# A change to a kernel

A Trainium2 kernel in raw Bass. Each change is traced through the code before it is run; then its result is given, and at the end why.

## The inputs

From the reference program:

~~~python
kernel_name = 'mk_macaron_d1_jaxref_r4_9a4957'
~~~

The reference program's inputs, by name, type and shape:

~~~text
L0_attn_x: float32 [4, 1024, 256]
L0_attn_ln_w: float32 [256]
L0_attn_ln_b: float32 [256]
L0_attn_W_in: float32 [256, 1120]
L0_attn_conv_w: float32 [4, 1, 544]
L0_attn_conv_b: float32 [544]
L0_attn_A_log: float32 [64]
L0_attn_Dp: float32 [64]
L0_attn_dt_bias: float32 [64]
L0_attn_rms_w: float32 [512]
L0_attn_W_out: float32 [512, 256]
L0_ffn_router_w: float32 [8, 256]
L0_ffn_w1: float32 [8, 256, 512]
L0_ffn_w2: float32 [8, 512, 256]
~~~

## The kernel

This version passes the check below. Parts that the changes do not touch are left out, as marked.

~~~python
import math
from contextlib import ExitStack
import concourse.bass as bass
from concourse import mybir
F32, F16, U8 = mybir.dt.float32, mybir.dt.float16, mybir.dt.uint8
U32, I32 = mybir.dt.uint32, mybir.dt.int32
ALU = mybir.AluOpType
ACT = mybir.ActivationFunctionType
AX = mybir.AxisListType
ds = bass.ds
P = 128
B, T, D = 4, 1024, 256
E, HID = 8, 512
QT = P // B
NT = B * T // P
KD, KH = D // P, HID // P
HT = NT // 2
UNIT = 64
CAP = UNIT * P
NS = 48
WSCALE = 64.0
WN = E * KD * HID
STEP = 2 * KD * HID
AT = 16512
EPS = 1e-5
DI, DS_, DC, NH = 512, 16, 4, 64
HP = DI // NH
NB = DI // P
C_ID, C_HALF, C_QM, C_IOTA, C_ECAP, C_TAB, C_OCT, C_TOK, C_PAD, C_UNIT = range(10)
GT_, NG = 4, 8
HG = NG // 2
PACK = 8
PHASES = (((4, 24), (6, 8), (8, 39)), ((3, 16), (5, 16), (6, 8), (8, 31)))
OLD = (4, 5)
TILES = (2 * NT * P + E * (P - 1)) // P
LT = -(-TILES // PACK) * PACK
# ... lines 37 to 41 left out
def first_tile(r, i):
    return sum(n for _, n in PHASES[r][:i])
def last_first(r):
    return first_tile(r, len(PHASES[r]) - 1)
def phase_of(r, s):
    return max(i for i in range(len(PHASES[r])) if first_tile(r, i) <= s)
def phase_no(r, i):
    return sum(len(phases) for phases in PHASES[:r]) + i
def settled(r):
    i = [groups for groups, _ in PHASES[r]].index(OLD[r]) + 1
    left = 2 * OLD[r] * GT_ + E - 1 - first_tile(r, i)
    for _, n in PHASES[r][i:-1]:
        left -= min(max(left - E, 0), n)
    return last_first(r) + left
XIN, YB, HB = 8, 3, 3
ROW = 2 * D + 6
SPARE = TILES - 2 * NT
NTAKE = 4
NIDX, NYL = 20, 8
NSTAGE = 8
XTH_FREE = 2 * (NSTAGE + 3)
ARENA, LAKE = 8984, 8952
CLAMP = -110.0
DOWN = 2.0 ** -20
ASCALE = 128.0
A_LOG_MAX = 88.0
# ... lines 68 to 71 left out
C_W = [P, P, QT, E, E, NS, NS, 2 * (NT + 1), LT, E + 1]
C_OFF = [sum(C_W[:i]) for i in range(len(C_W) + 1)]
V_LNW, V_LNB, V_CW, V_CB, V_RMS, V_DTB, V_DP, V_AL = range(8)
V_W = [KD, KD, (NB + 1) * DC, NB + 1, NB, NH, NB, NH]
V_OFF = [sum(V_W[:i]) for i in range(len(V_W) + 1)]
def number(r, s):
    return r * TILES + s
def slot_of(r, s):
    return r * LT + s
TILE_AT = {slot_of(r, s): (r, s) for r in range(2) for s in range(TILES)}
def before(ring, r, s):
    m = slot_of(r, s) - ring
    while m >= 0 and m not in TILE_AT:
        m -= ring
    return TILE_AT.get(m)
def takes(r, s):
    return sum(1 for m in TILE_AT if m % NTAKE == 0 and m <= slot_of(r, s))
UNITS = 1024
class Chain:
    def __init__(self, eng, sem):
        self.eng, self.sem, self.n = eng, sem, 0
    def link(self, ins):
        self.n += 1
        ins.then_inc(self.sem, 1)
        self.eng.wait_ge(self.sem, self.n)
def build(nc, a, out):
    with ExitStack() as ctx:
        def sb(name, shape, dt=F32):
            return ctx.enter_context(nc.sbuf_tensor(name, shape, dt))
        def sem(name):
            return ctx.enter_context(nc.semaphore(name))
        banks = [ctx.enter_context(nc.psum_tensor(f"bank{i}", [P, 512], F32)) for i in range(6)]
        two_banks = ctx.enter_context(nc.psum_tensor("bank67", [P, 1024], F32))
# ... lines 105 to 109 left out
        X = sb("X", [P, NT * D])
# ... lines 111 to 113 left out
        def const(i, n=None):
            return cst[:, C_OFF[i]:C_OFF[i] + (n or C_W[i])]
# ... lines 116 to 121 left out
        disp = nc.dram_tensor("disp", (E * CAP + SPARE * P, ROW), F16, kind="Internal").ap()
        turned_y = nc.dram_tensor("turned_y", (2 * P, DI), F32, kind="Internal").ap()
        ychosen = nc.dram_tensor("ychosen", (2 * NT * P + 2 * P * LT, D), F32, kind="Internal").ap()
# ... lines 125 to 127 left out
        def carve(cols, dt=F32, rows=P, of=arena):
            n = cols * (1 if dt != F16 else 0) or cols // 2
            at, used[0] = used[0], used[0] + n
            assert used[0] <= (ARENA if of is arena else LAKE), used[0]
            v = of[0:rows, at:at + n]
            return v if dt == F32 else v.bitcast(dt)
# ... lines 134 to 194 left out
        R = carve(NH * QT)
        bd = carve(NH * B * HP)
        GT = carve(DI)
# ... lines 198 to 202 left out
        U = [carve((NB + 1) * B * (QT + DC - 1), of=lake) for p in range(2)]
# ... lines 204 to 212 left out
        G = carve(DI, of=lake)
# ... lines 214 to 244 left out
        def S(name):
            if name not in s:
                s[name] = sem(name)
            return s[name]
        def hold(eng, name):
            eng.sem_inc(S(f"held_{name}"), 1)
        def until(routing, label):
            for at in routing:
                if at == label:
                    return
        def Xk(k):
            return X[:, ds(k * D, D)] if not isinstance(k, int) else X[:, k * D:(k + 1) * D]
        def tail(t):
            return t[:, 2 * D:ROW].bitcast(F32)
        def row(t, k, n):
            return t[:, ds(k * n, n)]
        xv = a["x"].rearrange("b (k t) d -> k b t d", t=QT)
        ov = out.rearrange("b (k t) d -> k b t d", t=QT)
        NCHUNK = E
# ... lines 264 to 267 left out
            def groups_of_x(first, n):
                for g in range(first, first + n):
                    for b in range(B):
                        sp.dma_start(X[b * QT:(b + 1) * QT, g * GT_ * D:(g + 1) * GT_ * D].rearrange("t (k d) -> t k d", d=D),
                                     a["x"][b].rearrange("(k t) d -> t k d", t=QT)[:, g * GT_:(g + 1) * GT_, :])\
                            .then_inc(S(f"x_in{g}"), 16)
# ... lines 274 to 286 left out
        def weight_part(k):
            n, j = k // 2, k % 2
            w, at = (w1, w2)[n // NCHUNK], (n % NCHUNK) * 1024 + j * 512
            return n, w["h"][:, at:at + 512], w["l"][:, at:at + 512], stage[n % NSTAGE][:, j * 512:(j + 1) * 512]
        def split_high(act, k):
            n, hi, lo, raw = weight_part(k)
            act.wait_ge(S(f"stage_in{n % NSTAGE}"), 16 * (n // NSTAGE + 1))
            act.activation(hi, raw, ACT.Copy, scale=WSCALE).then_inc(S("high_done"), 1)
        def split_low(dve, k):
            n, hi, lo, raw = weight_part(k)
            dve.wait_ge(S("high_done"), k + 1)
            m = dve.scalar_tensor_tensor(out=lo, in0=raw, scalar=WSCALE, in1=hi, op0=ALU.mult, op1=ALU.subtract)
            m.then_inc(S("stage_used"), 1)
        def pair(g, h):
            return 2 * g + h
        def route_dve(dve, r, chain):
# ... lines 303 to 309 left out
            def start_count():
                dve.tensor_copy(counted[0][:, :], const(C_ECAP)).then_inc(S("counted"), 1)
            def stats(g):
                if r == 0:
                    dve.wait_ge(S(f"x_in{g}"), 16 * B)
                else:
                    dve.wait_ge(S("m_xout"), 16 * GT_ * (g + 1))
                for j in range(GT_):
                    m = dve.bn_stats(st[:, j * 6:(j + 1) * 6], Xk(g * GT_ + j))
                chain.link(m)
                for j in range(GT_):
                    m = dve.bn_aggr(row(mv, g * GT_ + j, 2), st[:, j * 6:(j + 1) * 6])
                chain.link(m)
                v = mv[:, :].rearrange("p (k two) -> p k two", two=2)[:, g * GT_:(g + 1) * GT_, 1]
                dve.tensor_scalar(row(var, g, GT_), v, EPS, None, ALU.add).then_inc(S("var"), 1)
            def norm(g):
                dve.wait_ge(S("rstd"), g0 + g + 1)
                for h in range(2):
# ... lines 328 to 453 left out
            dve.memset(taken[:, :], 0.0)
            stats(0)
            stats(1)
            yield ("stats", 1)
            if r:
                dve.wait_ge(S("m_intra"), NT)
            norm(0)
            low(0)
            for g in range(NG):
                ahead = g == 0 or (r == 0 and g == HG)
                if g + 2 < (NG if r else HG + 2):
                    stats(g + 2)
                    yield ("stats", g + 2)
                if g + 1 < NG and not (r == 0 and g == HG):
                    norm(g + 1)
                    yield ("norm", g + 1)
                choose(g)
                yield ("choose", g)
                if r == 0 and g == HG:
                    norm(g + 1)
                if ahead:
                    place_rows(g)
# ... lines 476 to 489 left out
                if r == 0 and g == HG:
# ... lines 491 to 493 left out
                    for late in range(HG + 2, NG):
                        stats(late)
                    yield ("stats", NG - 1)
                for i, (groups, _) in enumerate(PHASES[r]):
                    if groups == g + 1:
# ... lines 499 to 527 left out
            def ratio(g):
                act.wait_ge(S("dm"), g0 + g + 1)
                act.activation(ed[g % 2][:, :], dm[g % 2][:, :], ACT.Exp, scale=1.0 / WSCALE).then_inc(S("ed"), 1)
# ... lines 531 to 612 left out
            def power_of(g):
                pool.wait_ge(S("var"), g0 + g + 1)
                hold(pool, "pool")
                pool.tensor_tensor(row(rstd, g, GT_), row(var, g, GT_), row(mhalf, g, GT_), ALU.pow).then_inc(S("rstd"), 1)
            def spare():
                hold(pool, "pool")
                for i in range(SPARE):
                    pool.dma_start(disp[E * CAP + i * P:E * CAP + (i + 1) * P, :], zrow[:, :]).then_inc(S("spare"), 16)
# ... lines 621 to 642 left out
                                            drow[g % HG][:, j * ROW:(j + 1) * ROW], None).then_inc(S(f"scat_{g % HG}"), 16)
                    yield ("sent", g, i)
                if r == 0 and g == HG:
                    for late in range(HG + 2, NG):
                        power_of(late)
                    yield ("power", NG - 1)
        def pads(eng, r, experts):
            eng.wait_ge(S("zrow_set"), 2)
            eng.wait_ge(S("pad"), r + 1)
            for e in experts:
                at = eng.value_load(padi[0:1, e:e + 1], min_val=0, max_val=(E - 1) * CAP + NT * P)
                eng.dma_start(disp[ds(at, P), :], zrow[:, :]).then_inc(S("padded"), 16)
        def sent(eng, r, groups):
            for j in range(HG):
                uses = len(range(j, r * NG + groups, HG))
                if uses:
                    eng.wait_ge(S(f"scat_{j}"), 16 * 2 * GT_ * uses)
        def padded(eng, r):
            eng.wait_ge(S("padded"), 16 * E * (r + 1))
            eng.wait_ge(S("spare"), 16 * SPARE)
        COMBINE_AT, LOAD_AT, STORE_AT = 53, 57, 58
        EARLY = TILES - COMBINE_AT
        assert EARLY <= OLD[1] * GT_ and LOAD_AT >= settled(1)
        def first_row(eng, words, r, s):
            if s % 2 == 0 or not words:
                words[0] = eng.value_load(tabi[0:1, s // 2:s // 2 + 1], min_val=0, max_val=UNITS ** 2 - 1)
            unit = words[0] >> (UNITS.bit_length() - 1) if s % 2 else words[0] & (UNITS - 1)
            reg = eng.alloc_register(f"row_{eng.engine.name}_{r}_{s}")
            eng.reg_add(reg, eng.to_reg(eng.snap(unit * P)), 0)
            return eng.snap(reg, donate=True, min_val=0, max_val=E * CAP + (SPARE - 1) * P)
        def pool_tail(r, s):
            return s >= last_first(r) + XIN
        def rows_in(r, s):
            m = slot_of(r, s)
            return sum(16 if pool_tail(*TILE_AT[j]) else 32 for j in TILE_AT if j <= m and j % XIN == m % XIN)
        def tails_in(r, s):
            b = slot_of(r, s) // NTAKE
            return sum(16 for j in TILE_AT if j // NTAKE <= b and j // NTAKE % 2 == b % 2 and pool_tail(*TILE_AT[j]))
        SP_TURNS = {26: ("weights", "wo"), 28: ("weights", "wz"), 30: ("weights", "wx"), 32: ("weights", "wbc"), 33: ("weights", "wdt"),
                    34: ("weights", None), 50: ("load", 0), 51: ("load", 1), 58: ("load", 2), 66: ("load", 3)}
        def experts_sync(sp, r, turns=()):
            words = {}
            for s in range(TILES):
                i = phase_of(r, s)
                if s == first_tile(r, i):
                    if s == last_first(r):
                        pads(sp, r, range(0, E, 2))
                    sp.wait_ge(S("table"), phase_no(r, i) + 1)
                at = first_row(sp, words, r, s)
                if s == first_tile(r, i):
                    if s == last_first(r):
                        padded(sp, r)
                    sent(sp, r, PHASES[r][i][0])
                    if r == 0 and s == 0:
                        sp.wait_ge(S("stage_used"), XTH_FREE)
                was = before(XIN, r, s)
                if was:
                    sp.wait_ge(S("up"), number(*was) + 1)
                    sp.wait_ge(S("didx"), takes(*was))
                x = slot_of(r, s) % XIN
                sp.dma_start(xTh[x].rearrange("p (c t) -> p c t", t=P), disp[ds(at, P), 0:2 * D], transpose=True)\
                    .then_inc(S(f"xin_{x}"), 16)
                if not pool_tail(r, s):
                    sp.dma_start(xtail[x], disp[ds(at, P), 2 * D:ROW]).then_inc(S(f"xin_{x}"), 16)
                if s in SP_TURNS and r == 0:
                    until(turns, SP_TURNS[s])
                if r and s >= LOAD_AT:
                    if s == LOAD_AT:
                        all_stored(sp, number(r, settled(r)))
                    n = TILES - LOAD_AT
                    for k in range((s - LOAD_AT) * EARLY // n, (s - LOAD_AT + 1) * EARLY // n):
                        combine_load(sp, k)
        POOL_AT = ({3 + 7 * (i // (2 * GT_)) + i % (2 * GT_) * 3 // 4: ("sent", 5 + i // (2 * GT_), i % (2 * GT_)) for i in range(24)},
                   {1: ("power", 6), 10: ("power", 7)} |
                   {5 + i // 2: ("sent", 4, i) for i in range(2 * GT_)} |
                   {12 + i * 2 // 3: ("sent", 5 + i // (2 * GT_), i % (2 * GT_)) for i in range(24)})
        POOL_TURNS = {50: ("choice", 0, 0), 52: ("choice", 0, 1), 54: ("choice", 1, 0), 57: ("shift", 0), 58: ("choice", 1, 1),
                      62: ("choice", 2, 0), 68: ("shift", 1), 71: ("choice", 2, 1)}
        def experts_store(pool, r, routing, turns=()):
            until(routing, ("sent", 3, 2 * GT_ - 1) if r else ("power", NG - 1))
            words = {}
            for s in range(TILES):
                n = number(r, s)
                if s + XIN < TILES and pool_tail(r, s + XIN):
                    if s == last_first(r):
                        pool.wait_ge(S("table"), phase_no(r, len(PHASES[r]) - 1) + 1)
                        padded(pool, r)
                        sent(pool, r, NG)
                    at = first_row(pool, words, r, s + XIN)
                    pool.wait_ge(S("didx"), takes(*before(XIN, r, s + XIN)))
                    hold(pool, "pool")
                    x = slot_of(r, s + XIN) % XIN
                    pool.dma_start(xtail[x], disp[ds(at, P), 2 * D:ROW])\
                        .then_inc(S(f"tail_in{slot_of(r, s + XIN) // NTAKE % 2}"), 16)
                pool.wait_ge(S("didx"), takes(r, s))
                pool.wait_ge(S("ysb"), n + 1)
                hold(pool, "pool")
                place = slot_of(r, s) % NIDX
                pool.indirect_dma_start(ychosen, bass.IndirectOffsetOnAxis(ap=didx[:, place:place + 1], axis=0),
                                        ysb[n % YB][:, :], None).then_inc(S(f"yst_{n % YB}"), 16)
                if s in POOL_AT[r]:
                    until(routing, POOL_AT[r][s])
                if s in POOL_TURNS and r == 0:
                    until(turns, POOL_TURNS[s])
        PE_AT = ({0: ("logits", 5), 3: ("ranks", 5), 4: ("turned", 6), 5: ("logits", 6), 10: ("ranks", 6), 11: ("turned", 7),
                  12: ("logits", 7), 15: ("ranks", 7)},
                 {3: ("ranks", 4), 4: ("turned", 5), 5: ("logits", 5), 10: ("ranks", 5), 11: ("turned", 6), 12: ("logits", 6),
                  16: ("ranks", 6), 17: ("turned", 7), 18: ("logits", 7), 21: ("ranks", 7)})
        PE_TURNS = {60: ("turned_norm", 0), 63: ("projected", 0), 69: ("sums", 0), 73: ("turned_norm", 1), 76: ("projected", 1)}
        def experts_pe(pe, r, routing, turns=()):
            until(routing, ("logits", 4) if r else ("turned", 5))
            words = {}
            base = {}
            def expert(s):
                i = phase_of(r, s)
                if s == first_tile(r, i):
                    pe.wait_ge(S("table"), phase_no(r, i) + 1)
                    if s == 0:
                        pe.wait_ge(S("stage_used"), 2 * NCHUNK)
                if s % PACK == 0:
                    words[0] = pe.value_load(octi[0:1, s // PACK:s // PACK + 1], min_val=0, max_val=E ** PACK - 1)
                e = (words[0] >> (3 * (s % PACK))) & (E - 1)
                base[s] = pe.to_reg(pe.snap(e * STEP, min_val=0, max_val=(E - 1) * STEP))
            def places(s, offsets, at):
                regs = [pe.alloc_register(f"w_{r}_{s}_{at}_{o}") for o in offsets]
                for reg, o in zip(regs, offsets):
                    pe.reg_add(reg, base[s], at + o)
                return {o: pe.snap(reg, donate=True, min_val=at + o, max_val=at + o + (E - 1) * STEP,
                                   guaranteed_mod_val=0, out_of_modulus=2) - at for reg, o in zip(regs, offsets)}
            def chunk(where, o, n):
                return weights[:, ds(where[o], 2 * n)].bitcast(F16)
            def up(s):
                n, at = number(r, s), slot_of(r, s) % XIN
                pe.wait_ge(S(f"xin_{at}"), rows_in(r, s))
                if n >= 2:
                    pe.wait_ge(S("hr"), n - 1)
                x = xTh[at]
                where = places(s, [2 * (i * WN + c * HID + m * P) for m in range(KH) for c in range(KD) for i in range(2)],
                               AT + 2 * (P - 1))
                for m in range(KH):
                    o = up_ps(n)[:, m * P:(m + 1) * P]
                    for c in range(KD):
                        hi, lo = x[:, c * P:(c + 1) * P], x[:, (KD + c) * P:(KD + c + 1) * P]
                        for n_, (w, v) in enumerate((("h", hi), ("h", lo), ("l", hi))):
                            mm = pe.matmul(o, chunk(where, 2 * ("hl".index(w) * WN + c * HID + m * P), P), v,
                                           start=c == 0 and n_ == 0, stop=c == KD - 1 and n_ == 2)
                mm.then_inc(S("up"), 1)
            def down(s):
                n = number(r, s)
                pe.wait_ge(S("hl"), n + 1)
                if n >= 2:
                    pe.wait_ge(S("ysb"), n - 1)
                where = places(s, [2 * ((2 + i) * WN + c * D) for c in range(KH) for i in range(2)], AT)
                for c in range(KH):
                    hi, lo = hh[n % HB][:, c * P:(c + 1) * P], hl[n % HB][:, c * P:(c + 1) * P]
                    for n_, (x, w) in enumerate(((hi, "h"), (hi, "l"), (lo, "h"))):
                        mm = pe.matmul(down_ps(n), x, chunk(where, 2 * ((2 + "hl".index(w)) * WN + c * D), D),
                                       start=c == 0 and n_ == 0, stop=c == KH - 1 and n_ == 2)
                mm.then_inc(S("down"), 1)
            for s in range(TILES + 3):
                if s < TILES:
                    expert(s)
                if 1 <= s <= TILES:
                    up(s - 1)
                if s >= 3:
                    down(s - 3)
                if s - 1 in PE_AT[r]:
                    until(routing, PE_AT[r][s - 1])
                if s - 1 in PE_TURNS and r == 0:
                    until(turns, PE_TURNS[s - 1])
        def up_ps(n):
            return banks[6 + n % 2]
        def down_ps(n):
            return banks[4 + n % 2][:, 0:D]
        ACT_AT = ({1: ("rows", 6), 2: ("ratio", 5), 4: ("turned", 6), 8: ("rows", 7), 9: ("ratio", 6), 11: ("turned", 7),
                   14: ("ratio", 7)},
                  {1: ("rows", 5), 2: ("ratio", 4), 4: ("turned", 5), 9: ("rows", 6), 10: ("ratio", 5), 11: ("turned", 6),
                   15: ("rows", 7), 16: ("ratio", 6), 17: ("turned", 7), 20: ("ratio", 7)})
        PADS_AT = (20, 28)
        ACT_TURNS = {44: ("setup",), 50: ("choices", 0), 52: ("choices", 1), 59: ("shifted", 0), 61: ("normed", 0), 64: ("factors", 0),
                     65: ("channels", 0), 67: ("high", 0), 70: ("sums", 0), 73: ("shifted", 1), 75: ("normed", 1), 77: ("tanh", 0)}
        def experts_act(act, r, routing, turns=()):
            until(routing, ("turned", 4) if r else ("turned", 5))
            def relu(s):
                n = number(r, s)
                if n == 0:
                    act.wait_ge(S("stage_used"), 4 * NCHUNK)
                act.wait_ge(S("up"), n + 1)
                if n >= 2:
                    act.wait_ge(S("hq"), n - 1)
                act.activation(hr[n % 2][:, :], up_ps(n)[:, :], ACT.Relu, scale=1.0 / WSCALE).then_inc(S("hr"), 1)
                act.wait_ge(S("hr"), n + 1)
                if n >= HB:
                    act.wait_ge(S("down"), n - HB + 1)
                act.activation(hh[n % HB][:, :], hr[n % 2][:, :], ACT.Square).then_inc(S("hh"), 1)
            def yout(s):
                n = number(r, s)
                act.wait_ge(S("down"), n + 1)
                if n >= YB:
                    act.wait_ge(S(f"yst_{n % YB}"), 16 * (n // YB))
                act.activation(ysb[n % YB][:, :], down_ps(n), ACT.Copy).then_inc(S("ysb"), 1)
            for s in range(TILES + 2):
                if s < TILES:
                    relu(s)
                if s >= 2:
                    yout(s - 2)
                if s in ACT_AT[r]:
                    until(routing, ACT_AT[r][s])
                if s in ACT_TURNS and r == 0:
                    until(turns, ACT_TURNS[s])
                if PADS_AT[r] <= s < PADS_AT[r] + E // 2:
                    pads(act, r, [2 * (s - PADS_AT[r]) + 1])
                if r and s >= STORE_AT and (s - STORE_AT) % GT_ == 0:
                    store_rows(act, (s - STORE_AT) // GT_)
        DVE_AT = ({0: ("stats", NG - 1), 1: ("choose", 5), 2: ("low", 6), 4: ("place", 5), 5: ("table", 1, 0), 6: ("table", 1, 2),
                   7: ("norm", 7), 8: ("choose", 6), 9: ("low", 7), 11: ("place", 6), 13: ("choose", 7), 16: ("place", 7),
                   17: ("table", 2, 0), 18: ("table", 2, 1), 19: ("table", 2, 2), 20: None},
                  {0: ("norm", 5), 1: ("choose", 4), 2: ("low", 5), 4: ("place", 4), 5: ("table", 1, 0), 6: ("table", 1, 2),
                   8: ("choose", 5), 9: ("low", 6), 11: ("place", 5), 12: ("table", 2, 0), 13: ("table", 2, 2), 14: ("choose", 6),
                   15: ("low", 7), 17: ("place", 6), 19: ("choose", 7), 22: ("place", 7), 24: ("table", 3, 0), 25: ("table", 3, 1),
                   26: ("table", 3, 2), 27: None})
        DVE_TURNS = {42: ("setup",), 55: ("stats", 0), 59: ("norm", 0), 66: ("steps", 0), 68: ("stats", 1), 71: ("norm", 1),
                     72: ("conv", 0, 0), 73: ("conv", 0, 1), 74: ("conv", 0, 2)}
        def experts_dve(dve, r, routing, chain, turns=()):
            def take(s0):
                w = min(NTAKE, TILES - s0)
                if pool_tail(r, s0):
                    dve.wait_ge(S(f"tail_in{slot_of(r, s0) // NTAKE % 2}"), tails_in(r, s0))
                for s in range(s0, s0 + w):
                    if not pool_tail(r, s):
                        dve.wait_ge(S(f"xin_{slot_of(r, s) % XIN}"), rows_in(r, s))
                    was = before(NIDX, r, s)
                    if was:
                        n = number(*was)
                        dve.wait_ge(S(f"yst_{n % YB}"), 16 * (n // YB + 1))
                m = slot_of(r, s0)
                x = tails.rearrange("p (s c) -> p s c", c=3)[:, m % XIN:m % XIN + w]
                pl = place[m // NTAKE % 2]
                other, at, pad = pl[:, 0:w], pl[:, NTAKE:NTAKE + w], pl[:, 2 * NTAKE:2 * NTAKE + w]
                chain.link(dve.tensor_tensor(other, x[:, :, 2], tabe[:, s0:s0 + w], ALU.not_equal))
                chain.link(dve.tensor_tensor(at, x[:, :, 0], other, ALU.add))
                chain.link(dve.tensor_tensor(pad, x[:, :, 1], const(C_PAD)[:, s0:s0 + w], ALU.mult))
                dve.tensor_tensor(didx[:, m % NIDX:m % NIDX + w], at, pad, ALU.add).then_inc(S("didx"), 1)
            def low(n):
                dve.wait_ge(S("hr"), n + 1)
                if n >= 2:
                    dve.wait_ge(S("hl"), n - 1)
                dve.tensor_tensor(hq[n % 2][:, :], hr[n % 2][:, :], hr[n % 2][:, :], ALU.mult).then_inc(S("hq"), 1)
                dve.wait_ge(S("hq"), n + 1)
                dve.wait_ge(S("hh"), n + 1)
                if n >= HB:
                    dve.wait_ge(S("down"), n - HB + 1)
                dve.tensor_tensor(hl[n % HB][:, :], hq[n % 2][:, :], hh[n % HB][:, :], ALU.subtract).then_inc(S("hl"), 1)
            until(routing, ("place", 3) if r else ("split",))
            for s in range(TILES):
                low(number(r, s))
                if s % NTAKE == 1:
                    take(s - 1)
                if s in DVE_AT[r]:
                    until(routing, DVE_AT[r][s])
                if s in DVE_TURNS and r == 0:
                    until(turns, DVE_TURNS[s])
                if r and s >= COMBINE_AT:
                    combine(dve, s - COMBINE_AT)
        def chosen(k):
            return ychosen[ds(k * (2 * P), 2 * P), :].rearrange("(p j) d -> p (j d)", j=2)
        def all_stored(eng, tiles):
            for p in range(YB):
                eng.wait_ge(S(f"yst_{p}"), 16 * len(range(p, tiles, YB)))
        def combine_load(sp, k):
            if k >= NYL:
                sp.wait_ge(S("yl_used"), k - NYL + 1)
            sp.dma_start(yl[k % NYL], chosen(k)).then_inc(S(f"yl_{k % NYL}"), 16)
        def combine_sync(sp):
            all_stored(sp, 2 * TILES)
            for k in range(EARLY, NT):
                combine_load(sp, k)
        def combine(dve, k):
            y = yl[k % NYL]
            dve.wait_ge(S(f"yl_{k % NYL}"), 16 * (k // NYL + 1))
            dve.scalar_tensor_tensor(out=Xk(k), in0=y[:, 0:D], scalar=row(wts, 2 * k, 1), in1=Xk(k),
                                     op0=ALU.mult, op1=ALU.add).then_inc(S("xhalf"), 1)
            dve.wait_ge(S("xhalf"), k + 1)
            dve.scalar_tensor_tensor(out=Xk(k), in0=y[:, D:2 * D], scalar=row(wts, 2 * k + 1, 1), in1=Xk(k),
                                     op0=ALU.mult, op1=ALU.add).then_inc(S("yl_used"), 1)
        def combine_dve(dve):
            for k in range(EARLY, NT):
                combine(dve, k)
        def store_rows(act, g):
            n = NT // 8
            act.wait_ge(S("yl_used"), n * (g + 1))
            for b in range(B):
                act.dma_start(out[b].rearrange("(k t) d -> t k d", t=QT)[:, g * n:(g + 1) * n, :],
                              X[b * QT:(b + 1) * QT, g * n * D:(g + 1) * n * D].rearrange("t (k d) -> t k d", d=D))\
                    .then_inc(S("stored"), 16)
        def store_out(act):
            for g in range(len(range(STORE_AT, TILES + 2, GT_)), 8):
                store_rows(act, g)
            act.wait_ge(S("stored"), 16 * B * 8)
        def vc(i, j=0, n=None):
            return vec[:, V_OFF[i] + j:V_OFF[i] + j + (n or V_W[i])]
        def heads(ap, n):
            return ap.unsqueeze(2).to_broadcast([ap.shape[0], NH, n])
        def by_head(ap):
            return ap.rearrange("p (h e) -> p h e", h=NH)
        def taps(p, lo, n):
            return U[p][:, :].rearrange("p (j b t) -> p j b t", b=B, t=QT + DC - 1)[:, :, :, lo:lo + n]
        def mamba_load(sp):
            sp.dma_start(vec[:, :], a["vectors"]).then_inc(S("m_in"), 16)
            for t, name in ((wo, "wo"), (wz, "wz"), (wx, "wx"), (wbc, "wbc"), (wdt, "wdt")):
                yield ("weights", name)
                sp.dma_start(t[:, :].rearrange("p (c n) -> p c n", n=a[name].shape[1]),
                             a[name].rearrange("(c p) n -> p c n", p=P)).then_inc(S("m_in"), 16)
        def after(eng, name, count):
            if count > 0:
                eng.wait_ge(S(name), count)
        def inside(k):
            return 0 <= k < NT
        NTAP = (DC - 1) * (NB + 1)
        TG = QT // 4
        FIRST, OVER, LAST = -5, -1, NT + 1
# ... lines 964 to 966 left out
        def by_heads(g):
            return R[:, :].rearrange("p (h t) -> p h t", t=QT)[:, :, g * TG:(g + 1) * TG]
        def mamba_dve(dve, routing, chain):
# ... lines 970 to 985 left out
            for j in range(NB):
                dve.tensor_scalar(diagD[:, j * P:(j + 1) * P], ident, vc(V_DP, j, 1), 0.5, ALU.mult, ALU.mult)\
                    .then_inc(S("m_wo"), 1)
            yield ("setup",)
            dve.wait_ge(S("m_expA"), 1)
            dve.tensor_scalar(negA[:, :], negA[:, :], -1.0, None, ALU.mult).then_inc(S("m_negA"), 1)
            dve.wait_ge(S("m_negA"), 1)
            def stats(k):
                dve.wait_ge(S("m_xsum"), 32 * (k + 1))
                chain.link(dve.bn_stats(ma[:, 0:6], Xk(k)))
                after(dve, "m_shift", 2 * k)
                hold(dve, "dve")
                chain.link(dve.bn_aggr(ma[:, 6:8], ma[:, 0:6]))
                dve.tensor_scalar(ma[:, 8:9], ma[:, 7:8], EPS, None, ALU.add)
                dve.tensor_scalar(ma[:, 9:10], ma[:, 7:8], 1.0 + EPS, EPS * EPS, ALU.mult, ALU.add).then_inc(S("m_va"), 1)
            def norm(k):
                dve.wait_ge(S("m_ra"), k + 1)
                dve.tensor_scalar(xn[:, :], Xk(k), ma[:, 6:7], ma[:, 11:12], ALU.subtract, ALU.mult).then_inc(S("m_xn"), 1)
            def steps(k):
                p = k % 2
                for n, (_, _, c) in enumerate(LOG1P):
# ... lines 1007 to 1012 left out
                                                  op0=ALU.mult, op1=ALU.mult))
                dve.tensor_scalar(a_[:, :], a_[:, :], CLAMP * DOWN, ASCALE / DOWN, ALU.max, ALU.mult).then_inc(S("m_log"), 1)
            def rest_of_log(k):
                p = k % 2
                dve.wait_ge(S("m_log"), k + 1)
                dve.wait_ge(S("m_high"), k + 1)
                dve.tensor_tensor(a16[p][:, NH:2 * NH], a_[:, :], a16[p][:, 0:NH], ALU.subtract).then_inc(S("m_a"), 1)
            def conv(k):
                p = k % 2
                dve.wait_ge(S("m_U"), k + 1)
                dve.wait_ge(S("m_Ub"), k + 1)
                for c in range(DC - 1):
                    for j in range(NB + 1):
                        o = cv[p][:, j * P:(j + 1) * P].rearrange("p (b t) -> p b t", t=QT)
                        if c:
                            dve.wait_ge(S("m_tap"), k * NTAP + ((c - 1) * (NB + 1) + j + 1))
                        dve.scalar_tensor_tensor(out=o, in0=taps(p, c, QT)[:, j], scalar=vc(V_CW, j * DC + c, 1), in1=o,
                                                 op0=ALU.mult, op1=ALU.add).then_inc(S("m_tap"), 1)
                    yield ("conv", k, c)
            def silu(k):
                p = k % 2
                dve.wait_ge(S("m_th"), k + 1)
                dve.scalar_tensor_tensor(out=th[:, :], in0=th[:, :], scalar=1.0, in1=cv[p][:, :],
                                         op0=ALU.add, op1=ALU.mult).then_inc(S("m_si"), 1)
            def masked(k):
                dve.wait_ge(S("m_si"), k + 1)
                dve.tensor_tensor(bc[k % 2][:, :], th[:, NB * P:], const(C_HALF), ALU.mult).then_inc(S("m_g"), 1)
            def pairs(k):
                dve.wait_ge(S("m_cbp"), k + 1)
                dve.tensor_tensor(cb[k % 2][:, :], cb_ps, const(C_QM), ALU.mult).then_inc(S("m_cb"), 1)
            def stepped(k):
                p = k % 2
                dve.wait_ge(S("m_xsp"), k + 1)
                dve.tensor_tensor(by_head(dtx[p][:, :]), by_head(banks[4][:, :]), heads(dt_[p][:, :], HP), ALU.mult)\
                    .then_inc(S("m_dtx"), 1)
            def gate_in(k):
                dve.wait_ge(S("m_tz"), k + 1)
                dve.scalar_tensor_tensor(out=gz[k % 2][:, :], in0=tz[:, :], scalar=1.0, in1=banks[3][:, :],
                                         op0=ALU.add, op1=ALU.mult).then_inc(S("m_gz"), 1)
            def carried(k):
                after(dve, "m_car", 16 * k)
                dve.wait_ge(S("m_inter"), k + 1)
                dve.wait_ge(S("m_ee"), k + 1)
                dve.tensor_tensor(by_head(yc[:, :]), by_head(across), heads(ee[:, 0:NH], HP), ALU.mult)\
                    .then_inc(S("m_yi"), 1)
            def weighted(k):
                dve.wait_ge(S("m_ee"), k + 1)
                dve.wait_ge(S("m_dtx"), k + 1)
                dve.tensor_tensor(by_head(dtxw[:, :]), by_head(dtx[k % 2][:, :]), heads(ee[:, NH:2 * NH], HP), ALU.mult)\
                    .then_inc(S("m_dtxw"), 1)
            def faded(k):
                dve.wait_ge(S("m_inter"), k + 1)
                dve.wait_ge(S("m_ee"), k + 1)
                after(dve, "m_state", 16 * k)
                by_half = Hs[:, :].rearrange("p (h e) -> p h e", e=HP)
                dve.tensor_tensor(by_half, by_half, ee[:, 2 * NH:].unsqueeze(2).to_broadcast([P, NH // 2, HP]), ALU.mult)\
                    .then_inc(S("m_Hd"), 1)
            def decays(k, g):
                dve.wait_ge(S("m_L"), 4 * k + g + 1)
                dve.wait_ge(S("m_cb"), k + 1)
                u = by_heads(g)
                dve.tensor_tensor(u, u, cb[k % 2][:, g * TG:(g + 1) * TG].unsqueeze(1).to_broadcast([P, NH, TG]), ALU.mult)\
                    .then_inc(S("m_M"), 1)
            def gate(k):
                p = k % 2
                dve.wait_ge(S("m_sum"), 16 * (k + 1))
                dve.wait_ge(S("m_gz"), k + 1)
                dve.tensor_tensor(G[:, :], yi[p][:, :], gz[p][:, :], ALU.mult).then_inc(S("m_G"), 1)
            for i in range(FIRST, LAST):
                if inside(i):
                    weighted(i)
                    carried(i)
                    faded(i)
                if inside(i + 1):
                    rest_of_log(i + 1)
                    yield ("rest", i + 1)
                if inside(i + 2):
                    stats(i + 2)
                    yield ("stats", i + 2)
                if inside(i):
                    decays(i, 0)
                    decays(i, 1)
                    decays(i, 2)
                if inside(i - 1):
                    gate(i - 1)
                if inside(i + 2):
                    norm(i + 2)
                    yield ("norm", i + 2)
                if inside(i):
                    decays(i, 3)
                if inside(i + 1):
                    yield from conv(i + 1)
                if i == NT - 1:
                    until(routing, ("stats", 1))
                if inside(i):
                    gate_in(i)
                if inside(i + 1):
                    silu(i + 1)
                    masked(i + 1)
                    yield ("masked", i + 1)
                if inside(i + 2):
                    steps(i + 2)
                    yield ("steps", i + 2)
                if inside(i + 1):
                    stepped(i + 1)
                    pairs(i + 1)
                if i == NT - 1:
                    until(routing, ("place", 0))
        def mamba_pool(pool, routing):
            pool.wait_ge(S("m_in"), 16 * 6)
            pool.memset(taps(1, QT, DC - 1), 0.0).then_inc(S("m_zeroed"), 1)
            def deviation(k):
                pool.wait_ge(S("m_va"), k + 1)
                hold(pool, "pool")
                pool.tensor_tensor(ma[:, 10:12], ma[:, 8:10], mhalf[:, 0:2], ALU.pow).then_inc(S("m_ra"), 1)
            def shift(k):
                after(pool, "m_xm", k)
                pool.wait_ge(S("m_ra"), k + 1)
                hold(pool, "pool")
                pool.tensor_scalar(ma[:, 12:13], ma[:, 10:11], 1.0, None, ALU.add).then_inc(S("m_shift"), 1)
                pool.tensor_scalar(ma[:, 13:14], ma[:, 6:7], ma[:, 10:11], -1.0, ALU.mult, ALU.mult).then_inc(S("m_shift"), 1)
            def rms(k):
                pool.wait_ge(S("m_ss"), k + 1)
                hold(pool, "pool")
                pool.tensor_scalar(mss[:, 1:2], mss[:, 0:1], 1.0 / DI, 4.0 * EPS, ALU.mult, ALU.add)\
                    .then_inc(S("m_ms"), 1)
                pool.wait_ge(S("m_ms"), k + 1)
                after(pool, "m_x", k)
                hold(pool, "pool")
                pool.tensor_tensor(mss[:, 2:3], mss[:, 1:2], mhalf[:, 0:1], ALU.pow).then_inc(S("m_rr"), 1)
            def add_out(k):
                pool.wait_ge(S("m_x"), k + 1)
                pool.wait_ge(S("m_xm"), k + 1)
                pool.dma_start(Xk(k), xo[k % 2][:, :], accum_op=ALU.add).then_inc(S("m_xout"), 16)
            def add_carried(k):
                pool.wait_ge(S("m_yd"), k + 1)
                pool.wait_ge(S("m_yi"), k + 1)
                pool.dma_start(yi[k % 2][:, :], yc[:, :], accum_op=ALU.add).then_inc(S("m_car"), 16)
            def add_state(k):
                pool.wait_ge(S("m_hn"), k + 1)
                pool.wait_ge(S("m_Hd"), k + 1)
                pool.dma_start(Hs[:, :], hn[:, :], accum_op=ALU.add).then_inc(S("m_state"), 16)
            def add_turned(k):
                p = k % 2
                pool.wait_ge(S("m_yw"), 64 * (k + 1))
                pool.wait_ge(S("m_car"), 16 * (k + 1))
                pool.dma_start(yi[p][:, :], turned_y[p * P:(p + 1) * P, :], accum_op=ALU.add).then_inc(S("m_sum"), 16)
            def add_choice(k, j):
                pool.wait_ge(S("m_yg"), 2 * k + j + 1)
                after(pool, "m_xsum", 16 * (2 * k + j))
                pool.dma_start(Xk(k), yg[k % 2][:, j * D:(j + 1) * D], accum_op=ALU.add).then_inc(S("m_xsum"), 16)
            for i in range(FIRST, LAST):
                if inside(i):
                    add_carried(i)
                if inside(i + 2):
                    deviation(i + 2)
                    yield ("deviation", i + 2)
                if inside(i):
                    add_state(i)
                if inside(i + 2):
                    shift(i + 2)
                    yield ("shift", i + 2)
                if inside(i - 1):
                    rms(i - 1)
                if inside(i + 3):
                    add_choice(i + 3, 1)
                    yield ("choice", i + 3, 1)
                if i == OVER:
                    all_stored(pool, TILES)
                    pool.memset(bd[:, :], 0.0).then_inc(S("m_zeroed"), 1)
                if i == NT - 1:
                    until(routing, ("power", 1))
                if inside(i):
                    add_turned(i)
                if inside(i + 4):
                    add_choice(i + 4, 0)
                    yield ("choice", i + 4, 0)
                if i == NT:
                    until(routing, ("sent", 0, 2 * GT_ - 1))
                if inside(i - 1):
                    add_out(i - 1)
        def mamba_sync(sp):
            def load(k):
                after(sp, "m_xsum", 32 * (k - 1))
                sp.dma_start(yg[k % 2][:, :], chosen(k)).then_inc(S(f"yg_{k % 2}"), 16)
            def spread(k):
                if k == 0:
                    sp.wait_ge(S("m_zeroed"), 2)
                sp.wait_ge(S("m_dtx"), k + 1)
                after(sp, "m_intra", k)
                for b in range(B):
                    sp.dma_start(bd[b * QT:(b + 1) * QT, b * DI:(b + 1) * DI], dtx[k % 2][b * QT:(b + 1) * QT, :])\
                        .then_inc(S("m_bd"), 16)
            def move(k):
                p = k % 2
                whole = turned_y[p * P:(p + 1) * P, :]
                after(sp, "m_sum", 16 * (k - 1))
                sp.wait_ge(S("m_y1"), k + 1)
                for j in range(4):
                    sp.dma_start(whole.rearrange("(b t) (j c) -> j t b c", b=B, j=4)[j],
                                 y1[j * QT:(j + 1) * QT, :].rearrange("t (b c) -> t b c", b=B)).then_inc(S("m_yw"), 16)
            yield from mamba_load(sp)
            sp.wait_ge(S("stage_used"), 4 * NCHUNK)
            yield ("weights", None)
            sp.dma_start(upto[:, :], a["upto"]).then_inc(S("m_upto"), 16)
            all_stored(sp, settled(0))
            for i in range(FIRST, LAST):
                if i == OVER:
                    all_stored(sp, TILES)
                if inside(i):
                    move(i)
                if inside(i + 5):
                    load(i + 5)
                    yield ("load", i + 5)
                if inside(i + 1):
                    spread(i + 1)
        def mamba_act(act, routing):
            act.wait_ge(S("m_in"), 16 * 6)
            act.wait_ge(S("m_alog"), 2)
            act.activation(negA[:, :], negA[:, :], ACT.Exp).then_inc(S("m_expA"), 1)
            act.wait_ge(S("table"), len(PHASES[0]))
            for j in range(HG):
                act.wait_ge(S(f"scat_{j}"), 16 * 2 * GT_ * 2)
            yield ("setup",)
            def choices(k):
                p = k % 2
                act.wait_ge(S(f"yg_{p}"), 16 * (k // 2 + 1))
                for j in range(2):
                    act.activation(yg[p][:, j * D:(j + 1) * D], yg[p][:, j * D:(j + 1) * D], ACT.Identity,
                                   scale=row(wts, 2 * k + j, 1)).then_inc(S("m_yg"), 1)
            def sums(k):
                act.wait_ge(S("m_ep"), k + 1)
                after(act, "m_Hd", k)
                act.activation(ee[:, :], sums_ps, ACT.Exp, scale=1.0 / ASCALE).then_inc(S("m_ee"), 1)
            def decays(k, g):
                act.wait_ge(S("m_Lp"), 4 * k + g + 1)
                if g == 0:
                    after(act, "m_intra", k)
                act.activation(by_heads(g), banks[5 - g % 2][:, :].rearrange("p (t h) -> p h t", h=NH), ACT.Exp, scale=1.0 / ASCALE)\
                    .then_inc(S("m_L"), 1)
            def squares(k):
                act.wait_ge(S("m_G"), k + 1)
                act.activation(tz[:, :], G[:, :], ACT.Square, accum_out=mss[:, 0:1]).then_inc(S("m_ss"), 1)
            def turned_gate(k):
                act.wait_ge(S("m_GTp"), k + 1)
                after(act, "m_o", k)
                act.activation(GT[:, :], banks[1][:, :], ACT.Copy).then_inc(S("m_GT"), 1)
            def gate_in(k):
                act.wait_ge(S("m_z"), k + 1)
                after(act, "m_ss", k)
                after(act, "m_gz", k)
                act.activation(tz[:, :], banks[3][:, :], ACT.Tanh, scale=0.5).then_inc(S("m_tz"), 1)
            def shifted(k):
                act.wait_ge(S("m_shift"), 2 * (k + 1))
                act.wait_ge(S("m_xn"), k + 1)
                act.activation(Xk(k), Xk(k), ACT.Identity, scale=ma[:, 12:13], bias=ma[:, 13:14]).then_inc(S("m_xm"), 1)
# ... lines 1269 to 1275 left out
            def out_of_heads(k):
                after(act, "m_yw", 64 * k)
                act.wait_ge(S("m_intra"), k + 1)
                act.activation(y1[:, :].rearrange("t (b r e) -> t r b e", b=B, e=HP),
                               banks[6][:, :].rearrange("t (r b e) -> t r b e", b=B, e=HP), ACT.Copy).then_inc(S("m_y1"), 1)
            def tanh_conv(k):
                act.wait_ge(S("m_tap"), (k + 1) * NTAP)
                after(act, "m_xsp", k)
                after(act, "m_xdp", k)
                after(act, "m_g", k)
                act.activation(th[:, :], cv[k % 2][:, :], ACT.Tanh, scale=0.5).then_inc(S("m_th"), 1)
            def steps(k):
                act.wait_ge(S("m_dtp"), k + 1)
                after(act, "m_a", k)
# ... lines 1290 to 1293 left out
            def factors(k):
                act.wait_ge(S("m_abs"), 2 * k + 2)
                for n, (c, _, _) in enumerate(LOG1P):
                    act.activation(sq[:, n * NH:(n + 1) * NH], e_[:, :], ACT.Square, scale=c, bias=centre[:, n:n + 1])\
                        .then_inc(S("m_e"), 1)
            def last_taps(k):
                p = k % 2
                act.wait_ge(S("m_U"), k) if k else act.wait_ge(S("m_zeroed"), 1)
                after(act, "m_Ub", k)
                after(act, "m_tap", (k - 1) * NTAP)
                act.activation(taps(p, 0, DC - 1), taps(1 - p, QT, DC - 1), ACT.Copy)
# ... lines 1305 to 1322 left out
            def high_log(k):
                act.wait_ge(S("m_log"), k + 1)
                after(act, "m_Lp", 4 * (k - 1))
                act.activation(a16[k % 2][:, 0:NH], a_[:, :], ACT.Copy).then_inc(S("m_high"), 1)
            def spread_c(k):
                act.wait_ge(S("m_g"), k + 1)
                after(act, "m_inter", k - 1)
                act.activation(cm[k % 2][:, :], bc[k % 2][B * DS_:, :], ACT.Copy).then_inc(S("m_cm"), 1)
            def finish(k):
                act.wait_ge(S("m_o"), k + 1)
                act.wait_ge(S("m_rr"), k + 1)
                after(act, "m_xout", 16 * (k - 1))
                act.activation(xo[k % 2][:, :], banks[5][:, 0:D], ACT.Identity, scale=mss[:, 2:3]).then_inc(S("m_x"), 1)
            def skipped(k):
                act.wait_ge(S("m_xdp"), k + 1)
                after(act, "m_G", k - 1)
                act.activation(yi[k % 2][:, :], banks[3][:, :], ACT.Copy).then_inc(S("m_yd"), 1)
            def state(k):
                act.wait_ge(S("m_sp"), k + 1)
                after(act, "m_state", 16 * k)
                act.activation(hn[:, :], banks[7][:, 0:DI // 2], ACT.Copy).then_inc(S("m_hn"), 1)
            def turned_b(k):
                act.wait_ge(S("m_cbp"), k + 1)
                act.wait_ge(S("m_cb"), k + 1)
                act.activation(bt[k % 2][:, :], bt_ps, ACT.Copy).then_inc(S("m_bt"), 1)
            for i in range(FIRST, LAST):
# ... lines 1349 to 1379 left out
                if inside(i + 2):
                    steps(i + 2)
                    factors(i + 2)
                    channels_bc(i + 2)
# ... lines 1384 to 1431 left out
            def decays(k, g):
                p = k % 2
                if g == 0:
                    after(pe, "m_x", k - 1)
                elif g == 1:
                    pe.wait_ge(S("m_dtx"), k + 1)
                else:
                    pe.wait_ge(S("m_L"), 4 * k + g - 1)
                for t in range(g * TG, (g + 1) * TG):
                    o = banks[5 - g % 2][:, (t - g * TG) * NH:(t - g * TG + 1) * NH]
                    for n in range(2):
                        m = pe.matmul(o, upto[:, t * P:(t + 1) * P], a16[p][:, n * NH:(n + 1) * NH], start=n == 0, stop=n == 1)
                m.then_inc(S("m_Lp"), 1)
# ... lines 1445 to 1452 left out
            def gate_in(k):
                pe.wait_ge(S("m_yd"), k + 1)
                proj(banks[3][:, :], wz, DI, 0, k % 2, True).then_inc(S("m_z"), 1)
# ... lines 1456 to 1470 left out
            def turned_norm(k):
                pe.wait_ge(S("m_xn"), k + 1)
                after(pe, "m_ee", k)
                for c in range(KD):
                    m = pe.transpose(banks[0][:, c * P:(c + 1) * P], xn[:, c * P:(c + 1) * P], ident)
                m.then_inc(S("m_xT"), 1)
# ... lines 1477 to 1483 left out
            def project_bc(k):
                pe.wait_ge(S("m_xnT"), k + 1)
                after(pe, "m_Ub", k)
                after(pe, "m_cb", k - 1)
                after(pe, "m_bt", k - 1)
                proj(banks[2][:, 0:P], wbc, P, 0, k % 2, False).then_inc(S("m_bcp"), 1)
# ... lines 1490 to 1529 left out
            def skipped(k):
                after(pe, "m_gz", k)
                for j in range(NB):
                    m = pe.matmul(banks[3][:, j * P:(j + 1) * P], th[:, j * P:(j + 1) * P], diagD[:, j * P:(j + 1) * P],
                                  start=True, stop=True)
                m.then_inc(S("m_xdp"), 1)
# ... lines 1536 to 1571 left out
        def _(sp):
            sync_load(sp)
            turns = mamba_sync(sp)
            experts_sync(sp, 0, turns)
            until(turns, None)
            experts_sync(sp, 1)
            combine_sync(sp)
# ... lines 1579 to 1588 left out
        def _(pool):
            routing = route_pool(pool, 0)
            later = route_pool(pool, 1)
            turns = mamba_pool(pool, later)
            experts_store(pool, 0, routing, turns)
            until(turns, None)
            experts_store(pool, 1, later)
# ... lines 1596 to 1606 left out
        def _(pe):
            routing = route_pe(pe, 0)
            later = route_pe(pe, 1)
            turns = mamba_pe(pe, later)
            experts_pe(pe, 0, routing, turns)
            until(turns, None)
            experts_pe(pe, 1, later)
# ... lines 1614 to 1638 left out
def kernel(**inputs):
# ... lines 1640 to 1644 left out
    W = g["attn_W_in"]
# ... lines 1646 to 1661 left out
    a = {k: nc.dram_tensor(f"in_{k}", v.shape, mybir.dt.from_np(v.dtype), kind="ExternalInput").ap()
         for k, v in arrays.items()}
    out = nc.dram_tensor("out", (B, T, D), F32, kind="ExternalOutput").ap()
# ... lines 1665 to 1668 left out
~~~

## The check

Each version is built for the chip and then run in the instruction-level simulator with its race detector on. The run must end, and the outputs must be finite and agree with the reference within bounds. A version can fail by a data race, a semaphore race, a deadlock, NaN or inf, wrong values, a read of memory that it has not written, or a refusal by the build. The simulator fills memory that was never written with NaN and refuses most reads of bytes that still belong to an earlier tile.

## Change 1, to the kernel above

~~~diff
--- before.py
+++ after.py
@@ -716,8 +716,8 @@
                    {1: ("power", 6), 10: ("power", 7)} |
                    {5 + i // 2: ("sent", 4, i) for i in range(2 * GT_)} |
                    {12 + i * 2 // 3: ("sent", 5 + i // (2 * GT_), i % (2 * GT_)) for i in range(24)})
-        POOL_TURNS = {50: ("choice", 0, 0), 52: ("choice", 0, 1), 54: ("choice", 1, 0), 57: ("shift", 0), 58: ("choice", 1, 1),
-                      62: ("choice", 2, 0), 68: ("shift", 1), 71: ("choice", 2, 1)}
+        POOL_TURNS = {50: ("choice", 0, 0), 52: ("choice", 0, 1), 54: ("choice", 1, 0), 57: ("shift", 0),
+                      62: ("choice", 2, 0), 68: ("deviation", 1), 71: ("choice", 2, 1)}
         def experts_store(pool, r, routing, turns=()):
             until(routing, ("sent", 3, 2 * GT_ - 1) if r else ("power", NG - 1))
             words = {}
@@ -861,7 +861,7 @@
                    8: ("choose", 5), 9: ("low", 6), 11: ("place", 5), 12: ("table", 2, 0), 13: ("table", 2, 2), 14: ("choose", 6),
                    15: ("low", 7), 17: ("place", 6), 19: ("choose", 7), 22: ("place", 7), 24: ("table", 3, 0), 25: ("table", 3, 1),
                    26: ("table", 3, 2), 27: None})
-        DVE_TURNS = {42: ("setup",), 55: ("stats", 0), 59: ("norm", 0), 66: ("steps", 0), 68: ("stats", 1), 71: ("norm", 1),
+        DVE_TURNS = {42: ("setup",), 55: ("stats", 0), 59: ("norm", 0), 64: ("stats", 1), 66: ("steps", 0), 71: ("norm", 1),
                      72: ("conv", 0, 0), 73: ("conv", 0, 1), 74: ("conv", 0, 2)}
         def experts_dve(dve, r, routing, chain, turns=()):
             def take(s0):
@@ -1086,9 +1086,6 @@
                 if inside(i + 1):
                     rest_of_log(i + 1)
                     yield ("rest", i + 1)
-                if inside(i + 2):
-                    stats(i + 2)
-                    yield ("stats", i + 2)
                 if inside(i):
                     decays(i, 0)
                     decays(i, 1)
@@ -1106,6 +1103,9 @@
                     until(routing, ("stats", 1))
                 if inside(i):
                     gate_in(i)
+                if inside(i + 3):
+                    stats(i + 3)
+                    yield ("stats", i + 3)
                 if inside(i + 1):
                     silu(i + 1)
                     masked(i + 1)
@@ -1162,11 +1162,14 @@
                 after(pool, "m_xsum", 16 * (2 * k + j))
                 pool.dma_start(Xk(k), yg[k % 2][:, j * D:(j + 1) * D], accum_op=ALU.add).then_inc(S("m_xsum"), 16)
             for i in range(FIRST, LAST):
-                if inside(i):
-                    add_carried(i)
                 if inside(i + 2):
                     deviation(i + 2)
                     yield ("deviation", i + 2)
+                if inside(i):
+                    add_carried(i)
+                if inside(i + 3):
+                    add_choice(i + 3, 1)
+                    yield ("choice", i + 3, 1)
                 if inside(i):
                     add_state(i)
                 if inside(i + 2):
@@ -1174,9 +1177,6 @@
                     yield ("shift", i + 2)
                 if inside(i - 1):
                     rms(i - 1)
-                if inside(i + 3):
-                    add_choice(i + 3, 1)
-                    yield ("choice", i + 3, 1)
                 if i == OVER:
                     all_stored(pool, TILES)
                     pool.memset(bd[:, :], 0.0).then_inc(S("m_zeroed"), 1)
~~~

### Trace

1. Hunks.
 - POOL_TURNS: drops `58: ("choice", 1, 1)`; 68 becomes `("deviation", 1)` instead of `("shift", 1)`.
 - DVE_TURNS: `("stats", 1)` moves from 68 to 64, ahead of `66: ("steps", 0)`.
 - `mamba_dve`: `stats(i + 2)`, formerly after `rest_of_log(i + 1)`, goes; `stats(i + 3)` comes after `gate_in(i)`. Touches `ma`, `m_xsum`, `m_shift`, `m_va`.
 - `mamba_pool`: `deviation(i + 2)` goes first, then `add_carried(i)`, then `add_choice(i + 3, 1)` before `add_state(i)`; the old choice place is removed. Touches `ma`, `yi`, `X`, `m_ra`, `m_car`, `m_xsum`.

2. Reachable turns. 2*NT*P + E*(P-1) = 8192 + 1016 = 9208, and 9208 // 128 = 71, which equals 24 + 8 + 39. DVE and Pool loop over s = 0..70, ACT to 72, PE to 73 (keys s-1 up to 72). So DVE keys 71 to 74 and Pool key 71 never fire; what they name runs in the later drain of `turns`.

3. Is `ma` overwritten early? At i = -2, DVE runs `norm(0)`, then `stats(1)`. The mean read by `norm(0)` precedes: before `bn_aggr` writes, DVE waits through `chain.link` for `bn_stats`, which stands behind `norm(0)` on DVE's strict FIFO. The other reader is `shift(0)` on Pool; `after(dve, "m_shift", 2 * k)` with k = 1 needs 2, both shift instructions. `deviation(0)`'s read of `ma[:, 8:10]` precedes `shift(0)` through `m_ra`. In a middle trip, i = 10, `norm(12)` precedes `stats(13)`, which waits for `m_shift` 26, hence `shift(12)`. Closed by that wait for Pool's reads, and by the `chain.link` wait after `bn_stats` for `norm(12)`.

4. Does `deviation(k)` overwrite `ma[:, 11:12]` before `norm(k-1)` reads it? It waits for `m_va` k+1, raised by the last instruction of `stats(k)`, behind `norm(k-1)` in DVE's queue. No.

5. Is X complete at `stats(1)`? It waits for `m_xsum` 64. The Pool turn at 57 now passes `deviation(0)`, `choice(1, 1)` and `shift(0)`. The choice needs `m_yg` 4 from ACT's `("choices", 1)` at 52. All lie below DVE's 64, so the wait is met.

6. Steady cycle: `stats(i+3)` now stands before `silu(i+1)` and needs Pool's `shift(i+2)`, behind `add_state(i)` and `add_choice(i+3, 1)`. ACT_TURNS puts choices(1) before shifted(0), and shifted(1) before tanh(0). `silu(i+1)` already waited for `m_th`, behind `shifted(i+2)`, which waits for that same shift. The order adds no visible cycle. At i = 28, `stats(31)` is the final one.

7. What else did the removed turn carry? Old key 68 ran the generator to `("stats", 1)`, yielded in trip i = -1 after `rest_of_log(0)`. So turn 68 also executed `dve.tensor_tensor(a16[p][:, NH:2 * NH], ...).then_inc(S("m_a"), 1)`. Its input `m_high` came from ACT's `67: ("high", 0)`.

8. Now `stats(1)` belongs to trip i = -2, before `steps(0)`. The last reachable DVE turn, 66, stops at `yield ("steps", 0)`. `rest_of_log(0)` comes in trip i = -1, named only by the unreachable keys 71 to 74. It therefore runs after the DVE loop has finished `low(70)`.

9. Who needs `a16`'s low half first? PE_TURNS has `69: ("sums", 0)`, fired when s - 1 = 69, at s = 70, after `up(69)` and `down(67)`. `up(70)` comes at s = 71. PE's `sums` body is left out. Printed: ACT's `sums` exponentiates `sums_ps` with `1.0 / ASCALE`, and PE's `decays` reads both halves of `a16` with no `m_a` wait of its own, so an earlier PE wait on `m_a` is likely. The schedule 67 high, 68 rest, 69 sums fits this.

10. Close the loop: PE at s = 70 waits for `m_a` 1. DVE raises it only after `low(70)`, which waits for `hr` 71. ACT's `relu(70)` waits for `up` 71. That comes from `up(70)`, behind PE's blocked wait. Four links, no outside producer: PE, DVE, ACT, PE.

11. Could anything else advance DVE's generator? Inside the tile loop `until(turns, ...)` is called only at listed keys, and nothing lies at 67 to 70. No.

12. Pool turn 68 needs `m_va` 2 from DVE's 64: met. `shift(1)` moves to the drain; its consumer `shifted(1)` at ACT 73 is unreachable in the loop, so no harm there.

13. Forecast: the buffer orders hold, but the moved stats takes `rest_of_log(0)` out of the tile loop while PE's `sums(0)` stays inside it. The circular wait is met on every schedule, given the implied `m_a` wait in the omitted body. Were that wait absent, an unordered read of `a16` would take its place. A hang is expected first.

Verdict before the run: it deadlocks (chance of passing: 8 in 100).

### Result

The version deadlocked.

~~~text
DeadlockException: Deadlock detected!
simulate(): machine quiescent with 5 timeline(s) still parked — deadlock:
  Core 0: ACT waits for PE, PE waits for DVE, DVE waits for ACT.
  Core 0: ACT is stuck at I-4465 (EventSemaphore, just before kernel.py:833): up (Sem131) is 70 and must be >= 71. PE I-23028 (Matmult, kernel.py:787) would add 1, but comes 36 instructions after I-22978, where PE is stuck; 71 more instructions would add to it.
  Core 0: PE is stuck at I-22978 (EventSemaphore, just before kernel.py:1419): m_a (Sem198) is 0 and must be >= 1. DVE I-12970 (TensorTensor, kernel.py:1019) would add 1, but comes 5 instructions after I-12962, where DVE is stuck; 31 more instructions would add to it.
  Core 0: DVE is stuck at I-12962 (EventSemaphore, just before kernel.py:890): hr (Sem171) is 70 and must be >= 71. ACT I-4466 (Activation, kernel.py:833) would add 1, but comes 1 instruction after I-4465, where ACT is stuck; 71 more instructions would add to it.
  Core 0: PL is stuck at I-9271 (EventSemaphore, just before kernel.py:741): ysb (Sem175) is 68 and must be >= 69. ACT I-4472 (Activation, kernel.py:843) would add 1, but comes 5 instructions after I-4465, where ACT is stuck; 73 more instructions would add to it.
  Core 0: SP is stuck at I-1566 (EventSemaphore, just before kernel.py:1197): yst_0 (Sem139) is 368 and must be >= 384. PL I-9283 (DMACopy, kernel.py:741) would add 16, but comes 7 instructions after I-9271, where PL is stuck; 24 more instructions would add to it.
~~~

## Trying a fix

Steps 7 to 10 hold: PE waits for `m_a` 1 (kernel.py:1419), DVE for `hr` 71, ACT for `up` 71. The repair must run `rest_of_log(0)` at DVE turn 68, between `("high", 0)` and `("sums", 0)`; its own yield, `("rest", 0)`, allows that without moving `stats(1)` back.

~~~diff
--- before.py
+++ after.py
@@ -862,5 +862,5 @@
                    15: ("low", 7), 17: ("place", 6), 19: ("choose", 7), 22: ("place", 7), 24: ("table", 3, 0), 25: ("table", 3, 1),
                    26: ("table", 3, 2), 27: None})
-        DVE_TURNS = {42: ("setup",), 55: ("stats", 0), 59: ("norm", 0), 64: ("stats", 1), 66: ("steps", 0), 71: ("norm", 1),
+        DVE_TURNS = {42: ("setup",), 55: ("stats", 0), 59: ("norm", 0), 64: ("stats", 1), 66: ("steps", 0), 68: ("rest", 0), 71: ("norm", 1),
                      72: ("conv", 0, 0), 73: ("conv", 0, 1), 74: ("conv", 0, 2)}
         def experts_dve(dve, r, routing, chain, turns=()):
~~~

Turn 68 resumes after `("steps", 0)`, enters trip i = -1 and stops right after `rest_of_log(0)`. ACT's turn 67 supplies `m_high` 1, so `m_a` reaches 1 before PE needs it. No semaphore count changes. The remaining risk is the drain and the middle trips, which the first hang hid: `stats(i + 3)` now waits for `shift(i + 2)` before `silu(i + 1)`, and part of ACT's order is left out. The printed order suggests no cycle, so a pass is likely. Chance of passing: 87 in 100.

The patched version passed the check.

The run confirms that turn `68: ("rest", 0)` cures the hang and that the drain and middle trips finish; the patched version was not run on a chip. It keeps the whole change and adds no wait. The first try's "must run `rest_of_log(0)` at DVE turn 68" is too narrow: by the printed waits, key 67 or 69 would also serve. No run tests the Pool hunks alone.

## Why change 1 failed

Each engine meets its waits in program order, so an increment behind a blocked wait does not arrive until that wait is met, and here the three waits of PE, DVE and ACT each need the next; the code and the message bear this out. Before the change, `68: ("stats", 1)` ran `rest_of_log(0)` on its way, ahead of `low(70)`, and so kept this ring from closing. The Trainium skill's page on debugging hangs names an unsatisfiable set of semaphore waits as a usual cause, so a chip would hang too (not run).

The trace in hindsight. Steps 7 to 10 decided it. The "Four links" of step 10 are three waits in the message, one per engine. Step 9 inferred "an earlier PE wait on `m_a`" from left-out lines; the message shows PE parked on that wait, so the unordered read of `a16` that step 13 kept as an alternative falls away. Step 6 relied on the key order of ACT_TURNS, since ACT's trip body is partly left out; the patched version, which keeps the moved `stats(i + 3)`, bears it out.

To carry over. When a step moves across a yield in a generator that turn tables drive, list what each `until` used to run on its way to the label, and check for any increment dropped from it that its new place is not behind a wait that can be met only after the engine that needs the increment has gone on. The increment may come after that engine begins to wait. Count only keys that the loop reaches.
